# A change to a kernel

A Trainium2 kernel in raw Bass. Each change is traced through the code before it is run; then its result is given, and at the end why.

## The inputs

From the reference program:

~~~python
kernel_name = 'mk_metaformer_d1_conv_nchw512_r2_175e06'
~~~

The reference program's inputs, by name, type and shape:

~~~text
x: float32 [2, 256, 32, 32]
L0_conv_q_w1: float32 [128, 256]
L0_conv_q_g1: float32 [128]
L0_conv_q_b1: float32 [128]
L0_conv_q_w2: float32 [128, 128]
L0_conv_q_g2: float32 [128]
L0_conv_q_b2: float32 [128]
L0_conv_k_w1: float32 [128, 512]
L0_conv_k_g1: float32 [128]
L0_conv_k_b1: float32 [128]
L0_conv_k_w2: float32 [128, 128]
L0_conv_k_g2: float32 [128]
L0_conv_k_b2: float32 [128]
L0_conv_v_w: float32 [128, 512]
L0_conv_v_g: float32 [128]
L0_conv_v_b: float32 [128]
L0_conv_o_w: float32 [256, 128]
L0_conv_o_g: float32 [256]
L0_conv_o_b: float32 [256]
L0_ffn_Wg: float32 [256, 8]
L0_ffn_W1: float32 [8, 256, 1024]
L0_ffn_b1: float32 [8, 1024]
L0_ffn_W2: float32 [8, 1024, 256]
L0_ffn_b2: float32 [8, 256]
~~~

## The kernel

This version passes the check below. Parts that the changes do not touch are left out, as marked.

~~~python
from contextlib import ExitStack
import concourse.bass as bass
from concourse import mybir
F32 = mybir.dt.float32
F32R = mybir.dt.float32r
I32 = mybir.dt.int32
U32 = mybir.dt.uint32
ALU = mybir.AluOpType
ACT = mybir.ActivationFunctionType
AX = mybir.AxisListType
P = 128
B, C, N = 2, 256, 1024
TC = 128
KC = C // P
TOK = B * N
NBLK = TOK // P
UNIT = 512
UNITS = TOK // UNIT
BLKU = UNIT // P
E, H = 8, 1024
HJ = H // P
MBLK = TOK // P
LEAST = 4
BLOCKS = 2 * TOK // P + LEAST * E
TMAX = BLOCKS // 2
WIDE = 3
NQ = -(-(BLOCKS + E + MBLK) // WIDE) * WIDE
TILE = WIDE * P
HALF = NBLK // 2
ROW = C + E
RING = 4
WCOLS = KC * H + HJ * C
PIECE = WCOLS // HJ
SCALE = float(TC) ** -0.5
CHAN_EPS, TOK_EPS, GATE_EPS = 1e-6, 1e-5, 1e-6
def metaformer_kernel(nc, x_cn_d, x_tok_d, q1_d, q2_d, k1_d, k2_d, v_d, o_d, aff_d, og_d, ob_d,
                      wg_d, w1_d, b1_d, w2_d, b2_d, out_d):
    ctx = ExitStack()
    with ctx:
        def sb(name, shape, dt=F32, stack=ctx):
            return stack.enter_context(nc.sbuf_tensor(name, shape, dt))
        def sem(name):
            return ctx.enter_context(nc.semaphore(name))
        xs_d = nc.dram_tensor("xn_rows", (TOK, ROW), F32, kind="Internal").ap()
# ... lines 45 to 57 left out
        b1t = sb("b1t", [P, E * HJ])
        x1 = sb("x1", [P, NBLK, C])
        xn2 = sb("xn2", [P, NBLK, ROW])
        w_raw0 = sb("w_raw0", [P, WCOLS])
# ... lines 62 to 65 left out
        with ExitStack() as s:
            x_cn = sb("x_cn", [P, KC, TOK], stack=s)
            sq = [sb(f"sq{i}", [P, KC, UNIT], stack=s) for i in range(2)]
            std = sb("std", [P, UNITS, UNIT], stack=s)
# ... lines 70 to 80 left out
            og = sb("og", [P, C], stack=s)
            w_og = sb("w_og", [P, C], stack=s)
        with ExitStack() as s:
            pt_hi = [sb(f"pt_hi{i}", [P, N // P, UNIT], F32R, s) for i in range(2)]
            pt_lo = [sb(f"pt_lo{i}", [P, N // P, UNIT], F32R, s) for i in range(2)]
        s_w = ctx.enter_context(ExitStack())
        w_hi = [sb(f"w_hi{i}", [P, WCOLS], F32R, s_w) for i in range(2)]
        w_lo = [sb(f"w_lo{i}", [P, WCOLS], F32R, s_w) for i in range(2)]
        with ExitStack() as s:
            qk = [[sb(f"{n}{b}", [P, N], F32R, s) for n in ("q_hi", "q_lo", "k_hi", "k_lo")] for b in range(B)]
            vt = [[sb(f"{n}{b}", [P, N // P, TC], F32R, s) for n in ("vt_hi", "vt_lo")] for b in range(B)]
            prob = [sb(f"prob{i}", [P, N], stack=s) for i in range(2)]
        with ExitStack() as s:
            hot_r = sb("hot_r", [P, 2, HALF, P], F32R, s)
            hot_q = sb("hot_q", [P, 2, HALF, P], F32R, s)
        s_t = ctx.enter_context(ExitStack())
        h_raw = [sb(f"h_raw{i}", [P, TILE], stack=s_t) for i in range(RING)]
        h_hi = sb("h_hi", [P, HJ, TILE], F32R, s_t)
        h_lo = sb("h_lo", [P, HJ, TILE], F32R, s_t)
        x_hi = sb("x_hi", [P, KC, TILE], F32R, s_t)
        x_lo = sb("x_lo", [P, KC, TILE], F32R, s_t)
        b2b = sb("b2b", [P, E * C], stack=s_t)
        pad = sb("pad", [P, 4 * TOK + 2 * NBLK * TC + 2 * N - (RING + 2 * HJ + 2 * KC) * TILE - E * C], stack=s_t)
        score_next = sb("score_next", [P, WIDE, E])
        score = sb("score", [P, WIDE, E])
        s_y = ExitStack()
        with s_y:
            ctx_hi = sb("ctx_hi", [P, UNIT], F32R, s_y)
            ctx_lo = sb("ctx_lo", [P, UNIT], F32R, s_y)
            o_tmp = sb("o_tmp", [P, 2, C], stack=s_y)
            wo_hi = sb("wo_hi", [P, C], F32R, s_y)
            wo_lo = sb("wo_lo", [P, C], F32R, s_y)
            ob = sb("ob", [P, C], stack=s_y)
        s_y2 = ctx.enter_context(ExitStack())
        y_sum = sb("y_sum", [P, WIDE, C], stack=s_y2)
        y_out = sb("y_out", [P, WIDE, C], stack=s_y2)
        xg = sb("xg", [P, WIDE, ROW], stack=s_y2)
        gmax = sb("gmax", [P, B, KC])
        gsum = sb("gsum", [P, B, KC])
        gdot = sb("gdot", [P, B, KC])
        gvec = sb("gvec", [P, B, KC])
        kbias = sb("kbias", [P, B])
        vbias = sb("vbias", [P, B])
        rmax = sb("rmax", [P, NBLK])
        rneg = sb("rneg", [P, NBLK])
        rsum = sb("rsum", [P, NBLK])
        rinv = sb("rinv", [P, NBLK])
# ... lines 128 to 168 left out
        row_out = sb("row_out", [P, NQ], U32)
        idx_in = sb("idx_in", [P, WIDE], U32)
        idx_out = sb("idx_out", [P, WIDE], U32)
        banks = ctx.enter_context(nc.psum_tensor("banks", [P, 8, 512], F32))
        x_loaded = [sem(f"x_loaded{u}") for u in range(UNITS)]
        conv_loaded = sem("conv_loaded")
        xtok_loaded = sem("xtok_loaded")
        bias_loaded = sem("bias_loaded")
        w_loaded = [sem(f"w_loaded{i}") for i in range(2)]
        consts_made = sem("consts_made")
        pool_step = sem("pool_step")
        dve_step = sem("dve_step")
# ... lines 181 to 211 left out
        x1_ready = sem("x1_ready")
# ... lines 213 to 220 left out
        sel_ready = sem("sel_ready")
        rank_ready = sem("rank_ready")
        rank_taken = sem("rank_taken")
        hot_ready = sem("hot_ready")
        inv_ready = sem("inv_ready")
        inv_taken = sem("inv_taken")
        starts_ready = sem("starts_ready")
        table_step = sem("table_step")
        slots_ready = sem("slots_ready")
        xs_stored = sem("xs_stored")
        x1_stored = sem("x1_stored")
        x_gathered = sem("x_gathered")
        idx_in_set = sem("idx_in_set")
        idx_out_set = sem("idx_out_set")
        xg_turned = sem("xg_turned")
        xhi_done = sem("xhi_done")
        x_split = sem("x_split")
        l1_ready = sem("l1_ready")
        gelu_done = sem("gelu_done")
        h_hi_done = sem("h_hi_done")
        h_split = sem("h_split")
        l2_done = sem("l2_done")
        y_taken = sem("y_taken")
        y_ready = sem("y_ready")
        scores_kept = sem("scores_kept")
        score_moved = sem("score_moved")
        y_added = sem("y_added")
        y_free = sem("y_free")
        gathers_begun = sem("gathers_begun")
        adds_begun = sem("adds_begun")
        whi_done = sem("whi_done")
        w_split = sem("w_split")
        block = ctx.enter_context(nc.Block())
        PROJ = []
        for b in range(B):
            u, w = 2 * b, 2 * b + 1
            PROJ += [("q1", u), ("q1", w), ("q2", u), ("q2", w), ("k1", u), ("v", u), ("k1", w),
                     ("v", w), ("k2", u), ("k2", w)]
        AT = {item: n for n, item in enumerate(PROJ)}
        GROUPS = NBLK // BLKU
        XT_STEP = [4 * (i // 2) + 11 + i % 2 for i in range(NBLK // 2)]
        XT_BANK = [7] * 6 + [0, 1]
        STEPS = XT_STEP[-1] + 1
        LG_STEP, LG_BANK = (17, STEPS), (7, 2)
        RANK_STEP, RANK_BANK = (19, STEPS), (7, 3)
        INV_STEP, INV_BANK = (21, STEPS), (7, 4)
        def expert_range(eng, e):
            t0 = eng.value_load(starts[0:1, 0, e:e + 1], min_val=0, max_val=TMAX)
            t1 = eng.value_load(starts[0:1, 0, e + 1:e + 2], min_val=2, max_val=TMAX)
            odd0 = eng.value_load(starts[0:1, 1, e:e + 1], min_val=0, max_val=E)
            odd1 = eng.value_load(starts[0:1, 1, e + 1:e + 2], min_val=0, max_val=E)
            odd = eng.value_load(starts[0:1, 2, e:e + 1], min_val=0, max_val=1)
            return t0, t1, odd0, odd1, odd
        def load_expert(sp, e):
            raw = w_raw[e % 2]
            sp.dma_start(raw[:, 0:KC * H].rearrange("p (k h) -> p k h", k=KC),
                         w1_d[e].rearrange("(k p) h -> p k h", p=P)).then_inc(w_loaded[e % 2], 16)
            sp.dma_start(raw[:, KC * H:].rearrange("p (j d) -> p j d", j=HJ),
                         w2_d[e].rearrange("(j p) d -> p j d", p=P)).then_inc(w_loaded[e % 2], 16)
        @block.sync
        def _(sp):
            for u in range(UNITS):
                b, h = divmod(u, 2)
                sp.dma_start(x_cn[:, :, u * UNIT:(u + 1) * UNIT],
                             x_cn_d[b, :, h * UNIT:(h + 1) * UNIT].rearrange("(k p) n -> p k n", p=P)
                             ).then_inc(x_loaded[u], 16)
            for dst, src in ((w_q1, q1_d), (w_k1, k1_d), (w_v, v_d), (w_g, wg_d)):
                sp.dma_start(dst[:, :, :], src.rearrange("(k p) o -> p k o", p=P)).then_inc(conv_loaded, 16)
            for dst, src in ((w_q2, q2_d), (w_k2, k2_d), (w_o, o_d), (aff, aff_d),
                             (og, og_d.partition_broadcast(P)), (ob, ob_d.partition_broadcast(P))):
                sp.dma_start(dst[:, :], src).then_inc(conv_loaded, 16)
            sp.dma_start(x1[:, :, :], x_tok_d.rearrange("(i p) c -> p i c", p=P)).then_inc(xtok_loaded, 16)
            sp.dma_start(b1t[:, :], b1_d).then_inc(bias_loaded, 16)
            load_expert(sp, 0)
            sp.wait_ge(pv_ready, GROUPS)
            sp.dma_start(b2b[:, :], b2_d.partition_broadcast(P)).then_inc(bias_loaded, 16)
            def store_rows(half):
                sp.wait_ge(xn2_ready, HALF * (half + 1))
                sp.wait_ge(scores_ready, half + 1)
                sp.dma_start(xs_d[half * HALF * P:(half + 1) * HALF * P, :].rearrange("(i p) c -> p i c", p=P),
                             xn2[:, half * HALF:(half + 1) * HALF, :]).then_inc(xs_stored, 16)
            store_rows(0)
            sp.wait_ge(x1_ready, NBLK)
            sp.dma_start(out_d[0:TOK, :].rearrange("(i p) c -> p i c", p=P), x1[:, :, :]).then_inc(x1_stored, 16)
            sp.dma_start(out_d[TOK:TOK + TILE, :].rearrange("(i p) c -> p i c", p=P),
                         x1[:, 0:WIDE, :]).then_inc(x1_stored, 16)
            store_rows(1)
            sp.wait_ge(lg_ready, 2)
            load_expert(sp, 1)
            for e in range(2, E):
                sp.wait_ge(w_split, HJ * (e - 1))
                load_expert(sp, e)
        @block.gpsimd
        def _(pool):
            pool.memset(ident[:, :], 0.0).then_inc(pool_step, 1)
            pool.memset(below[:, :], -1.0).then_inc(pool_step, 1)
            pool.memset(avg[:, :], 1.0 / C).then_inc(consts_made, 1)
            pool.memset(ones[:, :], 1.0).then_inc(consts_made, 1)
            pool.memset(eps_c[:, :], CHAN_EPS).then_inc(consts_made, 1)
            pool.wait_ge(pool_step, 2)
            pool.affine_select(out=ident[:, :], in_=ident[:, :], compare_op=ALU.not_equal, fill=1.0, base=0,
                               pattern=[[-1, P]], channel_multiplier=1).then_inc(consts_made, 1)
            pool.affine_select(out=below[:, :], in_=below[:, :], compare_op=ALU.is_ge, fill=0.0, base=0,
                               pattern=[[-1, P]], channel_multiplier=1).then_inc(consts_made, 1)
            io = dict(allow_small_or_imprecise_dtypes=True)
            pool.iota(iota_r[:, :], [[1, P]], base=0, channel_multiplier=0, **io).then_inc(consts_made, 1)
            pool.iota(iota_e[:, :], [[1, E]], base=0, channel_multiplier=0, **io).then_inc(consts_made, 1)
            pool.iota(iota_blk[:, :, :], [[0, E], [P, MBLK]], base=0, channel_multiplier=0, **io
                      ).then_inc(consts_made, 1)
            pool.memset(seg[:, :, :], 1.0).then_inc(pool_step, 1)
            pool.wait_ge(pool_step, 3)
            pool.memset(seg[:, :, 0:1], 0.0).then_inc(consts_made, 1)
            pool.iota(run[0][:, :], [[TOK, E]], base=0, channel_multiplier=0, **io).then_inc(consts_made, 1)
            pool.memset(slot_id[:, :], 0.0).then_inc(consts_made, 1)
            pool.iota(token_id[:, :], [[P, NBLK]], base=1, channel_multiplier=1, **io).then_inc(consts_made, 1)
            pool.iota(spare_row[:, :].rearrange("p (a w) -> p a w", w=WIDE),
                      [[0, NQ // WIDE], [P, WIDE]], base=TOK + 1, channel_multiplier=1, **io).then_inc(consts_made, 1)
            pool.wait_ge(pv_ready, GROUPS)
            pool.wait_ge(w_loaded[0], 32)
            for k in range(HJ):
                c = slice(k * PIECE, (k + 1) * PIECE)
                pool.tensor_copy(w_hi[0][:, c], w_raw[0][:, c]).then_inc(whi_done, 1)
                pool.wait_ge(whi_done, k + 1)
                pool.tensor_tensor(w_lo[0][:, c], w_raw[0][:, c], w_hi[0][:, c].bitcast(F32),
                                   ALU.subtract).then_inc(w_split, 1)
            def gather(n, block):
                pool.tensor_copy(idx_in[:, :], row_in[:, bass.ds(block, WIDE)]).then_inc(idx_in_set, 1)
                pool.wait_ge(idx_in_set, n + 1)
                pool.sem_inc(gathers_begun, 1)
                for i in range(WIDE):
                    pool.indirect_dma_start(xg[:, i, :], None, xs_d,
                                            bass.IndirectOffsetOnAxis(ap=idx_in[:, i:i + 1], axis=0)
                                            ).then_inc(x_gathered, 16)
            pool.wait_ge(starts_ready, 1)
            pool.wait_ge(slots_ready, 1)
            pool.wait_ge(xs_stored, 32)
            gather(0, 0)
            pool.wait_ge(x1_stored, 32)
            def tile(t, block, width):
                pool.wait_ge(xg_turned, t + 1)
                pool.wait_ge(scores_kept, t + 1)
                pool.wait_ge(x_gathered, (t + 1) * (16 * WIDE))
                gather(t + 1, block + width)
                pool.tensor_copy(idx_out[:, :], row_out[:, bass.ds(block, WIDE)]).then_inc(idx_out_set, 1)
                pool.wait_ge(idx_out_set, t + 1)
                pool.wait_ge(y_ready, t + 1)
                pool.sem_inc(adds_begun, 1)
                for i in range(width):
                    pool.indirect_dma_start(out_d, bass.IndirectOffsetOnAxis(ap=idx_out[:, i:i + 1], axis=0),
                                            y_out[:, i, :], None, compute_op=ALU.add).then_inc(y_added, 16)
                pool.wait_ge(y_added, (block + width) * 16)
                pool.sem_inc(y_free, 1)
            pool.sem_inc(y_free, 1)
            for e in range(E):
                t0, t1, odd0, odd1, odd = expert_range(pool, e)
                with pool.If(odd):
                    tile(t0, t0 * 2 + odd0, WIDE)
                with pool.Else():
                    tile(t0, t0 * 2 + odd0, 2)
                with pool.Fori(t0 + 1, t1) as t:
                    tile(t, t * 2 + odd1, 2)
            t1 = pool.value_load(starts[0:1, 0, E:E + 1], min_val=2, max_val=TMAX)
            pool.wait_ge(x_gathered, (t1 + 1) * (16 * WIDE))
        @block.scalar
        def _(act):
            act.wait_ge(consts_made, 13)
            act.wait_ge(conv_loaded, 16 * 10)
            for u in range(UNITS):
                act.wait_ge(centred, u + 1)
                if u >= 2:
                    act.wait_ge(var_ready, u - 1)
                act.activation(sq[u % 2][:, :, :], x_cn[:, :, u * UNIT:(u + 1) * UNIT], ACT.Square
                               ).then_inc(sq_ready, 1)
            for u in range(UNITS):
                act.wait_ge(var_ready, u + 1)
                act.activation(std[:, u, :], banks[:, 4 + u, :], ACT.Sqrt, bias=eps_c[:, :]).then_inc(std_ready, 1)
            def take(kind, u):
                n = AT[kind, u]
                b = u // 2
                act.wait_ge(proj_ready, n + 1)
                if u >= 2:
                    if kind in ("q1", "k1"):
                        act.wait_ge(proj_ready, AT[kind[0] + "2", u - 2] + 1)
                    elif kind == "v":
                        act.wait_ge(vt_ready, u - 1)
                    else:
# ... lines 407 to 412 left out
            def vt_high(u):
                act.wait_ge(vt_ready, u + 1)
                act.activation(vt[u // 2][0][:, u % 2 * BLKU:(u % 2 + 1) * BLKU, :],
                               banks[:, 5 + u % 2, :].rearrange("p (i c) -> p i c", i=BLKU), ACT.Copy
                               ).then_inc(vt_hi_done, 1)
# ... lines 418 to 436 left out
            def exp_row(r):
                act.wait_ge(rmax_ready, r + 1)
                if r >= 2:
                    act.wait_ge(t_ready, 2 * (r - 1))
                act.activation(prob[r % 2][:, :].rearrange("p (h m) -> p h m", h=2),
                               banks[:, 2 * (r % 2):2 * (r % 2) + 2, :], ACT.Exp, bias=rneg[:, r:r + 1], scale=SCALE,
                               accum_out=rsum[:, r:r + 1]).then_inc(exp_done, 1)
            def pt_high(r, h):
                g, i = divmod(r, BLKU)
                act.wait_ge(t_ready, 2 * r + h + 1)
                if g >= 2:
                    act.wait_ge(pv_ready, g - 1)
                act.activation(pt_hi[g % 2][:, 4 * h:4 * h + 4, i * P:(i + 1) * P],
                               banks[:, 4 + h, :].rearrange("p (m n) -> p m n", m=4), ACT.Copy
                               ).then_inc(pt_hi_done, 1)
            act.wait_ge(k_split, UNITS)
            def ctx_high(g):
                act.wait_ge(pv_ready, g + 1)
                if g:
                    act.wait_ge(o_ready, 2 * g)
                act.activation(ctx_hi[:, :], banks[:, 6, :], ACT.Copy).then_inc(ctx_hi_done, 1)
            def token_norm(g):
                act.wait_ge(nmr_ready, g + 1)
                for i in range(g * BLKU, (g + 1) * BLKU):
                    act.activation(xn2[:, i, 0:C], x1[:, i, :], ACT.Identity, bias=nmr[:, i:i + 1],
                                   scale=rstd_i[:, i:i + 1].bitcast(F32)).then_inc(xn2_ready, 1)
            def xt_copy(i):
                act.wait_ge(xt_ready, i + 1)
                act.activation(xt2[:, 2 * i:2 * i + 2, :, :],
                               banks[:, XT_BANK[i], :].rearrange("p (i k n) -> p i k n", i=2, k=KC), ACT.Copy
                               ).then_inc(xt_copied, 1)
            def gate_exp(half):
                act.wait_ge(shifted, half + 1)
                act.activation(gate[:, :, :], lg[:, :, :], ACT.Exp).then_inc(expd, 1)
# ... lines 471 to 485 left out
            def x_high(n):
                act.wait_ge(xg_turned, n + 1)
                act.activation(x_hi[:, :, :], banks[:, 6:8, 0:TILE], ACT.Copy
                               ).then_inc(xhi_done, 1)
            def tile(t, e, width, split):
                w = width * P
                for j in range(HJ):
                    act.wait_ge(l1_ready, t * HJ + (j + 1))
                    act.wait_ge(h_split, t * HJ + (j + 1))
                    act.activation(h_raw[j % RING][:, 0:w], banks[:, j % RING, 0:w], ACT.Gelu,
                                   bias=b1t[:, e * HJ + j:e * HJ + j + 1]).then_inc(gelu_done, 1)
                    if split and e + 1 < E:
                        if j == 0:
                            act.wait_ge(w_loaded[(e + 1) % 2], 32 * ((e + 1) // 2 + 1))
                            act.wait_ge(l2_done, t * HJ + HJ)
                        c = slice(j * PIECE, (j + 1) * PIECE)
                        act.activation(w_hi[(e + 1) % 2][:, c], w_raw[(e + 1) % 2][:, c], ACT.Copy
                                       ).then_inc(whi_done, 1)
                x_high(t + 1)
            act.sem_inc(gelu_done, RING)
            x_high(0)
            act.wait_ge(bias_loaded, 32)
            act.wait_ge(starts_ready, 1)
            for e in range(E):
                t0, t1, _, _, odd = expert_range(act, e)
                with act.If(odd):
                    tile(t0, e, WIDE, True)
                with act.Else():
                    tile(t0, e, 2, True)
                with act.Fori(t0 + 1, t1) as t:
                    tile(t, e, 2, False)
        @block.vector
        def _(dve):
            steps = [0]
            def then(ins):
                steps[0] += 1
                ins.then_inc(dve_step, 1)
                dve.wait_ge(dve_step, steps[0])
# ... lines 524 to 530 left out
            def norm(u):
                c = x_cn[:, :, u * UNIT:(u + 1) * UNIT]
                dve.wait_ge(std_ready, u + 1)
                then(dve.reciprocal(std[:, u, :], std[:, u, :]))
                dve.tensor_tensor(c, c, std[:, u:u + 1, :].broadcast_to([P, KC, UNIT]), ALU.mult
                                  ).then_inc(normed, 1)
            def global_max(b):
                dve.wait_ge(normed, 2 * b + 2)
                then(dve.tensor_reduce(gmax[:, b, :], x_cn[:, :, b * N:(b + 1) * N], AX.X, ALU.max))
                dve.tensor_scalar(gmax[:, b, :], gmax[:, b, :], -1.0, None, ALU.mult).then_inc(gmax_ready, 1)
            def global_vector(b):
                dve.wait_ge(gexp_ready, KC * (b + 1))
                for k in range(KC):
                    then(dve.scalar_tensor_tensor(sq[k][:, :, :].rearrange("p h n -> p (h n)"), sq[k][:, :, :].rearrange("p h n -> p (h n)"), 1.0 / N, x_cn[:, k, b * N:(b + 1) * N],
                                                  ALU.mult, ALU.mult, accum_out=gdot[:, b, k:k + 1]))
                then(dve.reciprocal(gsum[:, b, :], gsum[:, b, :]))
                dve.tensor_tensor(gvec[:, b, :], gdot[:, b, :], gsum[:, b, :], ALU.mult).then_inc(gvec_ready, 1)
                dve.wait_ge(gproj_ready, b + 1)
                dve.tensor_scalar(kbias[:, b:b + 1], banks[:, 4, 2 * b:2 * b + 1], aff[:, 4:5], aff[:, 5:6],
                                  ALU.mult, ALU.add).then_inc(dve_step, 1)
                dve.tensor_scalar(vbias[:, b:b + 1], banks[:, 4, 2 * b + 1:2 * b + 2], aff[:, 8:9], aff[:, 9:10],
                                  ALU.mult, ALU.add).then_inc(gbias_ready, 1)
                steps[0] += 1
            def split(kind, u, raw, done):
                hi, lo = qk[u // 2][0:2] if kind == "q2" else qk[u // 2][2:4]
                dve.wait_ge(proj_out, AT[kind, u] + 1)
                c = slice(u % 2 * UNIT, (u % 2 + 1) * UNIT)
                then(dve.tensor_copy(hi[:, c], raw[u % 2][:, :]))
                dve.tensor_tensor(lo[:, c], raw[u % 2][:, :], hi[:, c].bitcast(F32), ALU.subtract).then_inc(done, 1)
            def vt_low(u):
                dve.wait_ge(vt_hi_done, u + 1)
                c = slice(u % 2 * BLKU, (u % 2 + 1) * BLKU)
                hi, lo = vt[u // 2]
                dve.tensor_tensor(lo[:, c, :], banks[:, 5 + u % 2, :].rearrange("p (i c) -> p i c", i=BLKU),
                                  hi[:, c, :].bitcast(F32), ALU.subtract).then_inc(vt_split, 1)
# ... lines 566 to 569 left out
            norm(3)
            then(dve.tensor_tensor(w_og[:, :], w_o[:, :], og[:, :], ALU.mult))
            then(dve.tensor_copy(wo_hi[:, :], w_og[:, :]))
            dve.tensor_tensor(wo_lo[:, :], w_og[:, :], wo_hi[:, :].bitcast(F32), ALU.subtract).then_inc(wo_split, 1)
# ... lines 574 to 582 left out
            def row_max(r):
                dve.wait_ge(s_ready, r + 1)
                then(dve.tensor_reduce(rmax[:, r:r + 1], banks[:, 2 * (r % 2):2 * (r % 2) + 2, :], AX.XY, ALU.max))
                dve.tensor_scalar(rneg[:, r:r + 1], rmax[:, r:r + 1], -SCALE, None, ALU.mult).then_inc(rmax_ready, 1)
            def pt_low(r, h):
                g, i = divmod(r, BLKU)
                dve.wait_ge(pt_hi_done, 2 * r + h + 1)
                c = pt_hi[g % 2][:, 4 * h:4 * h + 4, i * P:(i + 1) * P]
                dve.tensor_tensor(pt_lo[g % 2][:, 4 * h:4 * h + 4, i * P:(i + 1) * P],
                                  banks[:, 4 + h, :].rearrange("p (m n) -> p m n", m=4), c.bitcast(F32),
                                  ALU.subtract).then_inc(pt_split, 1)
            def out_rows(g, pair):
# ... lines 595 to 598 left out
                for i in range(2):
                    k = g * BLKU + 2 * pair + i
                    ins = dve.scalar_tensor_tensor(o_tmp[:, i, :], banks[:, 7, i * C:(i + 1) * C], rinv[:, k:k + 1],
                                                   ob[:, :], ALU.mult, ALU.add)
                    if i == 0:
                        ins.then_inc(dve_step, 1)
# ... lines 605 to 609 left out
                for i in range(2):
                    k = g * BLKU + 2 * pair + i
                    dve.scalar_tensor_tensor(x1[:, k, :], o_tmp[:, i, :], 0.0, x1[:, k, :], ALU.max, ALU.add
                                             ).then_inc(x1_ready, 1)
                for i in range(2):
                    k = g * BLKU + 2 * pair + i
                    dve.wait_ge(x1_ready, k + 1)
                    dve.bn_stats(bst[:, k, :], x1[:, k, :]).then_inc(dve_step, 1)
                steps[0] += 2
                dve.wait_ge(dve_step, steps[0])
# ... lines 620 to 624 left out
            def inverse_std(g):
                c = slice(g * BLKU, (g + 1) * BLKU)
                y = rstd_i[:, c].bitcast(F32)
                then(dve.tensor_scalar(rv[:, c], mv[:, c, 1], TOK_EPS, None, ALU.add))
                dve.tensor_scalar(rhv[:, c], rv[:, c], -0.5, None, ALU.mult).then_inc(dve_step, 1)
                steps[0] += 1
                then(dve.tensor_scalar(ri0[:, c], rv[:, c].bitcast(I32), 1, None, ALU.logical_shift_right))
                then(dve.tensor_scalar(rstd_i[:, c], ri0[:, c], -1.0, float(0x5F3759DF), ALU.mult, ALU.add))
                for _ in range(3):
                    then(dve.tensor_tensor(rt[:, c], y, rhv[:, c], ALU.mult))
                    then(dve.tensor_tensor(rt[:, c], rt[:, c], y, ALU.mult))
                    then(dve.scalar_tensor_tensor(y, rt[:, c], 1.5, y, ALU.add, ALU.mult))
                dve.scalar_tensor_tensor(nmr[:, c], mv[:, c, 0], -1.0, y, ALU.mult, ALU.mult).then_inc(nmr_ready, 1)
            spread = [P, HALF, E]
            spread2 = [P, 2, HALF, E]
            def route_gates(half):
# ... lines 641 to 648 left out
                then(dve.tensor_tensor(gate[:, :, :], gate[:, :, :], g1[:, :].unsqueeze(2).broadcast_to(spread),
                                       ALU.mult))
                for i in range(HALF):
                    dve.max(top8[:, i, :], gate[:, i, :]).then_inc(dve_step, 1)
# ... lines 653 to 663 left out
                then(dve.tensor_tensor(g1[:, :], top8[:, :, 0], top8[:, :, 1], ALU.add))
                then(dve.tensor_scalar(g1[:, :], g1[:, :], GATE_EPS, None, ALU.add))
                then(dve.reciprocal(g1[:, :], g1[:, :]))
                then(dve.tensor_tensor(topg[:, :, :], top8[:, :, 0:2].rearrange("p i k -> p k i"),
                                       g1[:, :].unsqueeze(1).broadcast_to([P, 2, HALF]), ALU.mult))
                then(dve.tensor_tensor(scored[:, :, :, :], hot_e[:, :, :, :],
                                       topg[:, :, :].unsqueeze(3).broadcast_to(spread2), ALU.mult))
                dve.tensor_tensor(xn2[:, half * HALF:(half + 1) * HALF, C:], scored[:, 0, :, :], scored[:, 1, :, :],
                                  ALU.add).then_inc(scores_ready, 1)
            def route_ranks(half):
                dve.wait_ge(rank_ready, half + 1)
                bank = banks[:, RANK_BANK[half], :]
                then(dve.tensor_tensor_scan(incl[:, :, :].rearrange("p e i -> p (e i)"),
                                            seg[:, :, :].rearrange("p e i -> p (e i)"), bank[:, E * HALF:2 * E * HALF],
                                            0.0, ALU.mult, ALU.add))
                then(dve.tensor_tensor(incl[:, :, :], incl[:, :, :], run[half][:, :].unsqueeze(2)
                                       .broadcast_to([P, E, HALF]), ALU.add))
# ... lines 681 to 685 left out
                then(dve.tensor_tensor(pos3[:, :, :, :], hot_e[:, :, :, :],
                                       rank[:, :, :].rearrange("p e i -> p i e").unsqueeze(1).broadcast_to(spread2),
                                       ALU.mult))
                then(dve.tensor_reduce(posf[:, :, :], pos3[:, :, :, :], AX.X, ALU.add))
                then(dve.tensor_copy(posi[:, :, :], posf[:, :, :]))
                then(dve.tensor_scalar(qi[:, :, :], posi[:, :, :], 7, None, ALU.logical_shift_right))
                then(dve.tensor_scalar(ri[:, :, :], posi[:, :, :], P - 1, None, ALU.bitwise_and))
                then(dve.tensor_copy(qf[:, :, :], qi[:, :, :]))
                then(dve.tensor_copy(rf[:, :, :], ri[:, :, :]))
                if half:
                    dve.wait_ge(inv_ready, half)
                for k in range(2):
                    for i in range(HALF):
                        b = half * HALF + i
                        dve.tensor_scalar(hot_r[:, k, i, :], iota_r[:, :], rf[:, k, i:i + 1], None, ALU.is_equal
                                          ).then_inc(hot_ready, 1)
                        dve.tensor_scalar(hot_q[:, k, i, :], iota_r[:, :], qf[:, k, i:i + 1], token_id[:, b:b + 1],
                                          ALU.is_equal, ALU.mult).then_inc(hot_ready, 1)
            def take_inverse(half):
                dve.wait_ge(inv_ready, half + 1)
                flat = slot_local[:, :, :].rearrange("p e m -> p (e m)")
                if half == 0:
                    dve.tensor_copy(flat, banks[:, INV_BANK[0], 0:P]).then_inc(inv_taken, 1)
                else:
                    dve.wait_ge(inv_taken, 1)
                    dve.tensor_tensor(flat, flat, banks[:, INV_BANK[1], 0:P], ALU.add).then_inc(inv_taken, 1)
            dve.wait_ge(xtok_loaded, 16)
            for step in range(STEPS):
                if step < NBLK:
                    row_max(step)
                if 1 <= step <= NBLK:
                    pt_low(step - 1, 0)
                    pt_low(step - 1, 1)
                if step >= 8 and step % 4 == 0 and step // 4 - 2 < GROUPS:
                    g = step // 4 - 2
                    dve.wait_ge(ctx_hi_done, g + 1)
                    dve.tensor_tensor(ctx_lo[:, :], banks[:, 6, :], ctx_hi[:, :].bitcast(F32),
                                      ALU.subtract).then_inc(ctx_split, 1)
                if step == LG_STEP[0]:
                    route_gates(0)
                if step == RANK_STEP[0]:
                    route_ranks(0)
                if step == INV_STEP[0]:
                    take_inverse(0)
                if step >= 9 and step % 4 in (1, 2) and step // 4 - 2 < GROUPS:
                    out_rows(step // 4 - 2, step % 4 - 1)
                    if step % 4 == 2:
                        inverse_std(step // 4 - 2)
            route_gates(1)
            route_ranks(1)
            then(dve.tensor_tensor(count[:, :], run[2][:, :], run[0][:, :], ALU.subtract))
            then(dve.tensor_tensor(over[:, :, :], count[:, :].unsqueeze(2).broadcast_to([P, E, MBLK]),
                                   iota_blk[:, :, :], ALU.is_gt))
            then(dve.tensor_reduce(blocks[:, :], over[:, :, :], AX.X, ALU.add))
            then(dve.tensor_scalar(blocks_i[:, :], blocks[:, :], float(LEAST), None, ALU.max))
            then(dve.tensor_scalar(parts_i[:, 0, :], blocks_i[:, :], 1, None, ALU.logical_shift_right))
            then(dve.tensor_scalar(parts_i[:, 1, :], blocks_i[:, :], 1, None, ALU.bitwise_and))
            then(dve.tensor_copy(parts[:, :, :], parts_i[:, :, :]))
            pa, pb = parts, parts_b
            for sh in (1, 2, 4):
                then(dve.tensor_copy(pb[:, :, 0:sh], pa[:, :, 0:sh]))
                then(dve.tensor_tensor(pb[:, :, sh:], pa[:, :, sh:], pa[:, :, :E - sh], ALU.add))
                pa, pb = pb, pa
            then(dve.memset(starts[0:1, :, :], 0))
            then(dve.tensor_copy(starts[0:1, 2, 0:E], parts_i[0:1, 1, :]))
            dve.tensor_copy(starts[0:1, 0:2, 1:], pa[0:1, :, :]).then_inc(starts_ready, 1)
            dve.wait_ge(starts_ready, 1)
            take_inverse(1)
            dve.wait_ge(inv_taken, 2)
            for e in range(E):
                t0 = dve.value_load(starts[0:1, 0, e:e + 1], min_val=0, max_val=TMAX)
                odd0 = dve.value_load(starts[0:1, 1, e:e + 1], min_val=0, max_val=E)
                dve.tensor_copy(slot_id[:, bass.ds(t0 * 2 + odd0, MBLK)], slot_local[:, e, :]).then_inc(table_step, 1)
                dve.wait_ge(table_step, e + 1)
            then(dve.tensor_scalar(row_f[:, :], slot_id[:, :], -1.0, 0.0, ALU.add, ALU.max))
            then(dve.tensor_copy(row_in[:, :], row_f[:, :]))
            then(dve.scalar_tensor_tensor(empty[:, :], slot_id[:, :], 0.0, spare_row[:, :], ALU.is_equal, ALU.mult))
            then(dve.scalar_tensor_tensor(row_f[:, :], slot_id[:, :], -1.0, empty[:, :], ALU.add, ALU.add))
            dve.tensor_copy(row_out[:, :], row_f[:, :]).then_inc(slots_ready, 1)
            def x_low(n):
                dve.wait_ge(xhi_done, n + 1)
                dve.tensor_tensor(x_lo[:, :, :], banks[:, 6:8, 0:TILE], x_hi[:, :, :].bitcast(F32),
                                  ALU.subtract).then_inc(x_split, 1)
            def tile_scores(n):
                dve.wait_ge(x_gathered, (n + 1) * (16 * WIDE))
                dve.wait_ge(score_moved, n)
                dve.tensor_copy(score_next[:, :, :], xg[:, :, C:]).then_inc(scores_kept, 1)
            def move_scores(n):
                dve.wait_ge(scores_kept, n + 1)
                dve.tensor_copy(score[:, :, :], score_next[:, :, :]).then_inc(score_moved, 1)
            def tile(t, e, width, split):
                w = width * P
                for j in range(HJ):
                    dve.wait_ge(gelu_done, t * HJ + (j + 1 + RING))
                    dve.wait_ge(l2_done, t * HJ + (j + 1))
                    dve.tensor_copy(h_hi[:, j, 0:w], h_raw[j % RING][:, 0:w]).then_inc(h_hi_done, 1)
                    dve.wait_ge(h_hi_done, t * HJ + (j + 1))
                    dve.tensor_tensor(h_lo[:, j, 0:w], h_raw[j % RING][:, 0:w], h_hi[:, j, 0:w].bitcast(F32),
                                      ALU.subtract).then_inc(h_split, 1)
                    if split and e + 1 < E:
                        c = slice(j * PIECE, (j + 1) * PIECE)
                        dve.wait_ge(whi_done, HJ * (e + 1) + j + 1)
                        dve.tensor_tensor(w_lo[(e + 1) % 2][:, c], w_raw[(e + 1) % 2][:, c],
                                          w_hi[(e + 1) % 2][:, c].bitcast(F32), ALU.subtract).then_inc(w_split, 1)
                tile_scores(t + 1)
                x_low(t + 1)
                dve.wait_ge(l2_done, t * HJ + 2 * HJ)
                for i in range(width):
                    ins = dve.tensor_tensor(y_sum[:, i, :], banks[:, 4 + i % 2, i // 2 * C:(i // 2 + 1) * C],
                                            b2b[:, e * C:(e + 1) * C], ALU.add)
                ins.then_inc(y_taken, 1)
                dve.wait_ge(y_free, t + 1)
                dve.wait_ge(y_taken, t + 2)
                dve.wait_ge(score_moved, t + 1)
                for i in range(width):
                    ins = dve.tensor_scalar(y_out[:, i, :], y_sum[:, i, :], score[:, i, e:e + 1], None, ALU.mult)
                ins.then_inc(y_ready, 1)
                dve.wait_ge(y_ready, t + 1)
                move_scores(t + 1)
            dve.sem_inc(h_split, RING)
            dve.sem_inc(y_taken, 1)
            dve.wait_ge(x_gathered, 16 * WIDE)
            dve.tensor_copy(score_next[:, :, :], xg[:, :, C:]).then_inc(scores_kept, 1)
            move_scores(0)
            x_low(0)
            dve.wait_ge(bias_loaded, 32)
            for e in range(E):
                t0, t1, _, _, odd = expert_range(dve, e)
                with dve.If(odd):
                    tile(t0, e, WIDE, True)
                with dve.Else():
                    tile(t0, e, 2, True)
                with dve.Fori(t0 + 1, t1) as t:
                    tile(t, e, 2, False)
        @block.tensor
        def _(pe):
            def product3(out, a_hi, a_lo, b_hi, b_lo, start, stop):
                pe.matmul(out, a_hi, b_hi, start=start, stop=False)
                pe.matmul(out, a_hi, b_lo, start=False, stop=False)
                return pe.matmul(out, a_lo, b_hi, start=False, stop=stop)
            pe.wait_ge(consts_made, 13)
            for u in range(UNITS):
                pe.wait_ge(x_loaded[u], 16)
                for k in range(KC):
                    ins = pe.matmul(banks[:, u, :], avg[:, :], x_cn[:, k, u * UNIT:(u + 1) * UNIT],
                                    start=k == 0, stop=k == KC - 1)
                ins.then_inc(mean_ready, 1)
# ... lines 833 to 855 left out
            def project_global(b):
                pe.wait_ge(gvec_ready, b + 1)
                if b:
                    pe.wait_ge(gbias_ready, b)
                else:
                    pe.wait_ge(std_ready, 1)
                for i, w in enumerate((w_k1, w_v)):
                    for k in range(KC):
                        ins = pe.matmul(banks[:, 4, 2 * b + i:2 * b + i + 1], w[:, k, :], gvec[:, b, k:k + 1],
                                        start=k == 0, stop=k == KC - 1)
                ins.then_inc(gproj_ready, 1)
            def turn_v(u):
                pe.wait_ge(proj_out, AT["v", u] + 1)
                if u >= 2:
                    pe.wait_ge(vt_split, u - 1)
                else:
                    pe.wait_ge(std_ready, UNITS)
                for i in range(BLKU):
                    ins = pe.transpose(banks[:, 5 + u % 2, i * P:(i + 1) * P], vr[u % 2][:, i * P:(i + 1) * P],
                                       ident[:, :])
                ins.then_inc(vt_ready, 1)
# ... lines 877 to 901 left out
            def turn(r):
                pe.wait_ge(exp_done, r + 1)
                for h in range(2):
                    if r:
                        pe.wait_ge(pt_split, 2 * (r - 1) + h + 1)
                    for m in range(4):
                        ins = pe.transpose(banks[:, 4 + h, m * P:(m + 1) * P],
                                           prob[r % 2][:, (4 * h + m) * P:(4 * h + m + 1) * P], ident[:, :])
                    ins.then_inc(t_ready, 1)
            def context(g, quarter):
                if quarter == 0:
                    pe.wait_ge(pt_split, 2 * BLKU * (g + 1))
                    if g:
                        pe.wait_ge(ctx_split, g)
                v_hi, v_lo = vt[g // 2]
                for m in (2 * quarter, 2 * quarter + 1):
                    ins = product3(banks[:, 6, :], v_hi[:, m, :], v_lo[:, m, :],
                                   pt_hi[g % 2][:, m, :], pt_lo[g % 2][:, m, :], m == 0, m == 7)
                if quarter == 3:
                    ins.then_inc(pv_ready, 1)
# ... lines 922 to 950 left out
            def logits(half):
                pe.wait_ge(xt_copied, HALF // 2 * (half + 1))
                for i in range(HALF):
                    for k in range(KC):
                        ins = pe.matmul(banks[:, LG_BANK[half], i * E:(i + 1) * E], xt2[:, half * HALF + i, k, :],
                                        w_g[:, k, :], start=k == 0, stop=k == KC - 1)
                ins.then_inc(lg_ready, 1)
            def ranks(half):
                pe.wait_ge(sel_ready, half + 1)
                if half == 0:
                    pe.wait_ge(o_taken, 6)
                chosen = sel[:, :, :].rearrange("p e i -> p (e i)")
                bank = banks[:, RANK_BANK[half], :]
                pe.matmul(bank[:, 0:E * HALF], below[:, :], chosen, start=True, stop=True)
                pe.matmul(bank[:, E * HALF:2 * E * HALF], ones[:, :], chosen, start=True, stop=True
                          ).then_inc(rank_ready, 1)
            def inverse(half):
                if half == 0:
                    pe.wait_ge(xt_copied, 6)
                for m in range(2 * HALF):
                    k, i = divmod(m, HALF)
                    pe.wait_ge(hot_ready, 2 * (2 * HALF * half + m + 1))
                    ins = pe.matmul(banks[:, INV_BANK[half], 0:P], hot_r[:, k, i, :], hot_q[:, k, i, :],
                                    start=m == 0, stop=m == 2 * HALF - 1)
                ins.then_inc(inv_ready, 1)
# ... lines 976 to 999 left out
            def turn_x(n):
                pe.wait_ge(x_gathered, (n + 1) * (16 * WIDE))
                for i in range(WIDE):
                    for k in range(KC):
                        ins = pe.transpose(banks[:, 6 + k, i * P:(i + 1) * P], xg[:, i, k * P:(k + 1) * P],
                                           ident[:, :])
                ins.then_inc(xg_turned, 1)
            def layer1(t, e, j, width):
                pe.wait_ge(gelu_done, t * HJ + (j + 1))
                w = width * P
                for k in range(KC):
                    c = slice(k * H + j * P, k * H + (j + 1) * P)
                    ins = product3(banks[:, j % RING, 0:w], w_hi[e % 2][:, c], w_lo[e % 2][:, c], x_hi[:, k, 0:w],
                                   x_lo[:, k, 0:w], k == 0, k == KC - 1)
                ins.then_inc(l1_ready, 1)
            def layer2(t, e, j, width):
                pe.wait_ge(h_split, t * HJ + (j + 1 + RING))
                if j == 0:
                    pe.wait_ge(y_taken, t + 1)
                c = slice(KC * H + j * C, KC * H + (j + 1) * C)
                for i in range(width):
                    r = slice(i * P, (i + 1) * P)
                    out = banks[:, 4 + i % 2, i // 2 * C:(i // 2 + 1) * C]
                    pe.matmul(out, h_hi[:, j, r], w_hi[e % 2][:, c], start=j == 0 and i < 2, stop=False,
                              skip_group_check=width == WIDE)
                    pe.matmul(out, h_hi[:, j, r], w_lo[e % 2][:, c], start=False, stop=False,
                              skip_group_check=width == WIDE)
                    ins = pe.matmul(out, h_lo[:, j, r], w_hi[e % 2][:, c], start=False, stop=j == HJ - 1,
                                    skip_group_check=width == WIDE)
                ins.then_inc(l2_done, 1)
            def tile(t, e, width):
                pe.wait_ge(x_split, t + 1)
                for j in range(RING):
                    layer1(t, e, j, width)
                for j in range(RING, HJ):
                    layer2(t, e, j - RING, width)
                    layer1(t, e, j, width)
                turn_x(t + 1)
                for j in range(HJ - RING, HJ):
                    layer2(t, e, j, width)
            pe.sem_inc(l2_done, HJ)
            turn_x(0)
            pe.wait_ge(starts_ready, 1)
            for e in range(E):
                t0, t1, _, _, odd = expert_range(pe, e)
                pe.wait_ge(w_split, HJ * (e + 1))
                with pe.If(odd):
                    tile(t0, e, WIDE)
                with pe.Else():
                    tile(t0, e, 2)
                with pe.Fori(t0 + 1, t1) as t:
                    tile(t, e, 2)
def kernel(**inputs):
    import numpy as np
# ... lines 1054 to 1058 left out
    cn = np.ascontiguousarray(x.reshape(B, C, N))
    tok = np.ascontiguousarray(cn.transpose(0, 2, 1).reshape(TOK, C))
    aff = np.stack([a[n] for n in ("q_g1", "q_b1", "q_g2", "q_b2", "k_g1", "k_b1", "k_g2", "k_b2", "v_g", "v_b")],
                   axis=1)
# ... lines 1063 to 1069 left out
    args = [nc.dram_tensor(k, v.shape, mybir.dt.from_np(v.dtype), kind="ExternalInput").ap()
            for k, v in arrays.items()]
    out = nc.dram_tensor("out_rows", (TOK + TILE, C), F32, kind="ExternalOutput").ap()
    metaformer_kernel(nc, *args, out)
    rows = run_bass_kernel_spmd(nc, [arrays], core_ids=[0]).results[0]["out_rows"][:TOK]
    return np.ascontiguousarray(rows.reshape(B, N, C).transpose(0, 2, 1)).reshape(shape)
~~~

## The check

Each version is built for the chip and then run in the instruction-level simulator with its race detector on. The run must end, and the outputs must be finite and agree with the reference within bounds. A version can fail by a data race, a semaphore race, a deadlock, NaN or inf, wrong values, a read of memory that it has not written, or a refusal by the build. The simulator fills memory that was never written with NaN and refuses most reads of bytes that still belong to an earlier tile.

## Change 1, to the kernel above

~~~diff
--- before.py
+++ after.py
@@ -101,7 +101,6 @@
         x_lo = sb("x_lo", [P, KC, TILE], F32R, s_t)
         b2b = sb("b2b", [P, E * C], stack=s_t)
         pad = sb("pad", [P, 4 * TOK + 2 * NBLK * TC + 2 * N - (RING + 2 * HJ + 2 * KC) * TILE - E * C], stack=s_t)
-        score_next = sb("score_next", [P, WIDE, E])
         score = sb("score", [P, WIDE, E])
         s_y = ExitStack()
         with s_y:
@@ -241,12 +240,12 @@
         h_split = sem("h_split")
         l2_done = sem("l2_done")
         y_taken = sem("y_taken")
-        y_ready = sem("y_ready")
+        y_weighted = sem("y_weighted")
         scores_kept = sem("scores_kept")
-        score_moved = sem("score_moved")
         y_added = sem("y_added")
-        y_free = sem("y_free")
         gathers_begun = sem("gathers_begun")
+        scores_begun = sem("scores_begun")
+        weights_begun = sem("weights_begun")
         adds_begun = sem("adds_begun")
         whi_done = sem("whi_done")
         w_split = sem("w_split")
@@ -302,8 +301,6 @@
             store_rows(0)
             sp.wait_ge(x1_ready, NBLK)
             sp.dma_start(out_d[0:TOK, :].rearrange("(i p) c -> p i c", p=P), x1[:, :, :]).then_inc(x1_stored, 16)
-            sp.dma_start(out_d[TOK:TOK + TILE, :].rearrange("(i p) c -> p i c", p=P),
-                         x1[:, 0:WIDE, :]).then_inc(x1_stored, 16)
             store_rows(1)
             sp.wait_ge(lg_ready, 2)
             load_expert(sp, 1)
@@ -335,6 +332,9 @@
             pool.iota(token_id[:, :], [[P, NBLK]], base=1, channel_multiplier=1, **io).then_inc(consts_made, 1)
             pool.iota(spare_row[:, :].rearrange("p (a w) -> p a w", w=WIDE),
                       [[0, NQ // WIDE], [P, WIDE]], base=TOK + 1, channel_multiplier=1, **io).then_inc(consts_made, 1)
+            pool.wait_ge(xtok_loaded, 16)
+            pool.dma_start(out_d[TOK:TOK + TILE, :].rearrange("(i p) c -> p i c", p=P),
+                           x1[:, 0:WIDE, :]).then_inc(y_added, 16)
             pool.wait_ge(pv_ready, GROUPS)
             pool.wait_ge(w_loaded[0], 32)
             for k in range(HJ):
@@ -355,31 +355,39 @@
             pool.wait_ge(slots_ready, 1)
             pool.wait_ge(xs_stored, 32)
             gather(0, 0)
-            pool.wait_ge(x1_stored, 32)
-            def tile(t, block, width):
+            pool.wait_ge(x1_stored, 16)
+            def tile(t, e, block, width):
+                pool.wait_ge(x_gathered, (t + 1) * (16 * WIDE))
+                pool.sem_inc(scores_begun, 1)
+                pool.tensor_copy(score[:, :, :], xg[:, :, C:]).then_inc(scores_kept, 1)
+                pool.wait_ge(scores_kept, t + 1)
                 pool.wait_ge(xg_turned, t + 1)
-                pool.wait_ge(scores_kept, t + 1)
-                pool.wait_ge(x_gathered, (t + 1) * (16 * WIDE))
                 gather(t + 1, block + width)
+                pool.wait_ge(y_added, block * 16 + 16)
                 pool.tensor_copy(idx_out[:, :], row_out[:, bass.ds(block, WIDE)]).then_inc(idx_out_set, 1)
                 pool.wait_ge(idx_out_set, t + 1)
-                pool.wait_ge(y_ready, t + 1)
+                pool.wait_ge(y_taken, t + 2)
+                pool.sem_inc(weights_begun, 1)
+                for i in range(width):
+                    ins = pool.tensor_scalar(y_out[:, i, :], y_sum[:, i, :], score[:, i, e:e + 1], None, ALU.mult)
+                ins.then_inc(y_weighted, 1)
+                pool.wait_ge(y_weighted, t + 2)
                 pool.sem_inc(adds_begun, 1)
                 for i in range(width):
                     pool.indirect_dma_start(out_d, bass.IndirectOffsetOnAxis(ap=idx_out[:, i:i + 1], axis=0),
                                             y_out[:, i, :], None, compute_op=ALU.add).then_inc(y_added, 16)
-                pool.wait_ge(y_added, (block + width) * 16)
-                pool.sem_inc(y_free, 1)
-            pool.sem_inc(y_free, 1)
+            pool.sem_inc(y_weighted, 1)
             for e in range(E):
                 t0, t1, odd0, odd1, odd = expert_range(pool, e)
                 with pool.If(odd):
-                    tile(t0, t0 * 2 + odd0, WIDE)
+                    tile(t0, e, t0 * 2 + odd0, WIDE)
                 with pool.Else():
-                    tile(t0, t0 * 2 + odd0, 2)
+                    tile(t0, e, t0 * 2 + odd0, 2)
                 with pool.Fori(t0 + 1, t1) as t:
-                    tile(t, t * 2 + odd1, 2)
+                    tile(t, e, t * 2 + odd1, 2)
+            odd1 = pool.value_load(starts[0:1, 1, E:E + 1], min_val=0, max_val=E)
             t1 = pool.value_load(starts[0:1, 0, E:E + 1], min_val=2, max_val=TMAX)
+            pool.wait_ge(y_added, t1 * 32 + odd1 * 16 + 16)
             pool.wait_ge(x_gathered, (t1 + 1) * (16 * WIDE))
         @block.scalar
         def _(act):
@@ -766,13 +774,6 @@
                 dve.wait_ge(xhi_done, n + 1)
                 dve.tensor_tensor(x_lo[:, :, :], banks[:, 6:8, 0:TILE], x_hi[:, :, :].bitcast(F32),
                                   ALU.subtract).then_inc(x_split, 1)
-            def tile_scores(n):
-                dve.wait_ge(x_gathered, (n + 1) * (16 * WIDE))
-                dve.wait_ge(score_moved, n)
-                dve.tensor_copy(score_next[:, :, :], xg[:, :, C:]).then_inc(scores_kept, 1)
-            def move_scores(n):
-                dve.wait_ge(scores_kept, n + 1)
-                dve.tensor_copy(score[:, :, :], score_next[:, :, :]).then_inc(score_moved, 1)
             def tile(t, e, width, split):
                 w = width * P
                 for j in range(HJ):
@@ -787,26 +788,15 @@
                         dve.wait_ge(whi_done, HJ * (e + 1) + j + 1)
                         dve.tensor_tensor(w_lo[(e + 1) % 2][:, c], w_raw[(e + 1) % 2][:, c],
                                           w_hi[(e + 1) % 2][:, c].bitcast(F32), ALU.subtract).then_inc(w_split, 1)
-                tile_scores(t + 1)
                 x_low(t + 1)
                 dve.wait_ge(l2_done, t * HJ + 2 * HJ)
+                dve.wait_ge(y_weighted, t + 1)
                 for i in range(width):
                     ins = dve.tensor_tensor(y_sum[:, i, :], banks[:, 4 + i % 2, i // 2 * C:(i // 2 + 1) * C],
                                             b2b[:, e * C:(e + 1) * C], ALU.add)
                 ins.then_inc(y_taken, 1)
-                dve.wait_ge(y_free, t + 1)
-                dve.wait_ge(y_taken, t + 2)
-                dve.wait_ge(score_moved, t + 1)
-                for i in range(width):
-                    ins = dve.tensor_scalar(y_out[:, i, :], y_sum[:, i, :], score[:, i, e:e + 1], None, ALU.mult)
-                ins.then_inc(y_ready, 1)
-                dve.wait_ge(y_ready, t + 1)
-                move_scores(t + 1)
             dve.sem_inc(h_split, RING)
             dve.sem_inc(y_taken, 1)
-            dve.wait_ge(x_gathered, 16 * WIDE)
-            dve.tensor_copy(score_next[:, :, :], xg[:, :, C:]).then_inc(scores_kept, 1)
-            move_scores(0)
             x_low(0)
             dve.wait_ge(bias_loaded, 32)
             for e in range(E):
~~~

### Trace

1. The diff, in order.
- SBUF: `score_next` goes; `score` moves down 96 bytes per partition.
- Semaphores: `y_ready`, `score_moved` and `y_free` go; `y_weighted`, `scores_begun` and `weights_begun` come.
- SP: the store of `x1[:, 0:WIDE, :]` to the spare rows of `out_d` goes.
- Pool prologue: that store comes back after `pool.wait_ge(xtok_loaded, 16)`, counted on `y_added`.
- Pool tile: a copy from `xg` to `score`, a `y_added` wait moved ahead, and the weighting of `y_sum` into `y_out`. `x1_stored` is awaited at 16.
- Pool tail: a final `y_added` wait.
- DVE: the score copies and the weighting go; a wait on `y_weighted` comes before `y_sum`.

2. Layout. Does the moved `score` meet an overlaid buffer? The attention stack holds 8·1024 + 4·1024 + 2·1024 = 14336 words. The `s_t` stack is padded to 4·2048 + 2·16·128 + 2·1024 = 14336 words. `score` therefore starts just past both, and `s_y` and `s_y2` still start together. No new overlap arises, and space shrinks.

3. Operands. `pool.tensor_scalar` reads `y_sum` and a `[P, 1]` fp32 slice of `score`, and writes `y_out`, all in SBUF. `pool.tensor_copy` also uses SBUF only. The Trainium skill's GPSIMD page bars only PSUM, so nothing here is illegal for that reason.

4. Scores. At t=0 Pool waits `x_gathered` at 48 (three DMAs of 16), copies `xg[:, :, C:]`, then waits `scores_kept` at 1. `gather(1, ...)` follows that and `xg_turned` at 1, so both readers of `xg` have finished. At t=1 the copy overwrites `score`; tile 0's weighting read it, but Pool passed `pool.wait_ge(y_weighted, 2)` in tile 0. Each first read of `score` follows its own copy. At the last tile the extra gather is awaited by the final `x_gathered` wait. Closed.

5. `y_sum` and `y_weighted`. Pool's `sem_inc` makes `y_weighted` 1. DVE at t=0 waits for 1, writes `y_sum`, and takes `y_taken` from 1 to 2. Pool waits for 2, weights, and makes `y_weighted` 2. DVE at t=1 needs 2, so it cannot overwrite `y_sum` too soon. At middle tile t=5 the values are 6 for DVE, 7 for `y_taken`, 7 after weighting. Only the last of two or three Pool instructions increments: each core runs its share in order and the last completes when all eight have finished, so its count covers the earlier ones. No circular wait appears: Pool's gather for t+1 needs `xg_turned` at t+2 only in the following tile, while PE's `turn_x(t + 1)` needs just that gather.

6. `y_out` and `y_added`. Could an early increment from a later DMA meet a wait? Total issued before tile t is 16 for the spare store plus 16 per block. At block 0 the wait is 16, the store alone. If the first tile has width 3, the next waits 3·16+16 = 64, exactly all issued. With width 2 it is 48. Every wait demands the whole issued count before another DMA is issued, so no partial count is ambiguous. The last wait, `t1 * 32 + odd1 * 16 + 16`, equals 16·(2·t1 + odd1) + 16, all of them. Accumulates never overlap, and none touches the spare rows before their store has landed.

7. `x1_stored`. One SP DMA of 16 now increments it and Pool waits for 16. That covers rows 0 to 2047, which the adds target. Spare rows are 2048 to 2431, disjoint from it. Closed.

8. The relocated store. Its source is `x1[:, 0:WIDE, :]`, i.e. chunks 0, 1, 2 in SBUF. The writer before it is the `x_tok_d` load, ordered by `pool.wait_ge(xtok_loaded, 16)`. Who writes these bytes next? DVE, in `out_rows`:
`dve.scalar_tensor_tensor(x1[:, k, :], o_tmp[:, i, :], 0.0, x1[:, k, :], ALU.max, ALU.add).then_inc(x1_ready, 1)`.
At step 9, g=0 and pair=0 give k=0 and 1. At step 10, pair=1 gives k=2 and 3. Chunks 0, 1 and 2 are rewritten in place.

9. Does anything order the store's read before those writes? The removed SP store followed `sp.wait_ge(x1_ready, NBLK)`, 16, after every such write. The new one has as its only completion signal `y_added`. Its waiters are on Pool: first `pool.wait_ge(y_added, block * 16 + 16)` in tile 0, long after `slots_ready`, hence after all of DVE's `x1` writes. DVE's printed lines wait on `xtok_loaded`, `s_ready`, `pt_hi_done`, `ctx_hi_done` and the like, never on `y_added`.

10. Is there an indirect chain? Pool increments `consts_made` before issuing the store. After it, Pool waits `pv_ready` at 4 and signals `whi_done` and `w_split`. Those later signals show at most that the DMA was issued; the Trainium skill's DMA page says the completion semaphore is the available ordering, with all data landed only at the full 16. `pv_ready` runs from PE to Pool and gives DVE nothing about the store. No chain exists.

11. Left-out lines of `out_rows` (595 to 598, 605 to 609, 620 to 624) are unchanged. Before the change `y_added` rose only in Pool tiles, which follow `slots_ready` and so all of `out_rows`; a positive wait on it there would have hung the passing kernel. They cannot hold the missing edge.

12. Weighing. The spare rows' values are discarded, since only `[:TOK]` is returned, so either content gives correct numbers. The store probably finishes early in time, yet its read and DVE's writes at steps 9 and 10 remain unordered on every schedule. Semaphore counts, scores, `y_sum`, `y_out` and progress all close. The forecast is a data race on `x1` chunks 0 to 2, DMA read against DVE write. The remaining doubt is whether the detector judges order by waits or by simulated time.

Verdict before the run: it fails with a data race (chance of passing: 8 in 100).

### Result

The version failed with a data race.

~~~text
RaceCondition: Single-core race (core 0)
WRITE(x1) without proper synchronization with prior op READ(x1) that updates y_added to 16, but this WRITE only waited on y_added >= 0. The prior op is SDMA packets on SWDGE queue 0 (qPoolDynamic) engines 0,1,2,3,4,5,6,7,8,9,10,11,12,13,14,15 (#0 on engine 0).
Prior Instruction I-124 :  PL DMACopy wait:S[xtok_loaded]>=16 out=[dt.float32@out_rows_set+524288:[[256, 128], [32768, 3], [1, 256]]] in=[dt.float32@x1_set:[[4096, 128], [256, 3], [1, 256]]] queue=qPoolDynamic mode=Copy oob_is_err=True cce_op=AluOpType.bypass single_packet=False ant_dge_precooked=False  update:S[y_added]+=16
Current Instruction I-4213 : DVE TensorScalarPtr wait:S[dve_step]>=36 out=[dt.float32@x1_set:[[4096, 128], [1, 256]]] in=[dt.float32@o_tmp_set:[[512, 128], [1, 256]], 0, dt.float32@x1_set:[[4096, 128], [1, 256]]] op0=AluOpType.max reverse0=False op1=AluOpType.add reverse1=False apply_transpose=False is_tensor_scalar_addr=False is_scalar_tensor_tensor=True is_tensor_tensor_scan=False negate_second_output=False  update:S[x1_ready]++1
~~~

## Trying a fix

Steps 8 to 10 found this fault: I-124 is the relocated spare-row store, reading `x1` and counted on `y_added` to 16; I-4213 is `out_rows` rewriting `x1`, with `y_added >= 0`. DVE needs that completion before its loop; this keeps the early Pool store.

~~~diff
--- before.py
+++ after.py
@@ -719,4 +719,5 @@
                     dve.tensor_tensor(flat, flat, banks[:, INV_BANK[1], 0:P], ALU.add).then_inc(inv_taken, 1)
             dve.wait_ge(xtok_loaded, 16)
+            dve.wait_ge(y_added, 16)
             for step in range(STEPS):
                 if step < NBLK:
~~~

DVE now passes 16 on `y_added` before any `out_rows` write, so the store's read has ended. The store needs only `xtok_loaded` and Pool's own prologue, so no circular wait arises. The next `y_added` increments follow `slots_ready`, which DVE signals after this wait, so they cannot disturb its count. No space changes. The remaining risk is a second fault in the moved score or weighting code, whose counts closed in steps 4 to 6. Chance of passing: 90 in 100.

The patched version passed the check.

The pass confirms that a DVE wait for the store's full count removes the race, and shows no second fault behind it; the patched version was not run on a chip. The patch cures the fault. "DVE needs that completion before its loop" asks too much: the first `x1` write comes at step 9, so a wait just before the `out_rows` call would also do. The patch also orders DVE's steps 0 to 8 after the store, which the fault does not require.

## Why change 1 failed

The deciding rule, given by the Trainium skill's DMA page, is that a DMA may be taken to have finished with its bytes once its full completion count has been awaited; the message shows that DVE had waited only on `y_added >= 0`, and nothing else here orders the write after the read. Before the change `sp.wait_ge(x1_ready, NBLK)` put the store after all 16 writes. The unordered pair exists on a chip too, but the late read could alter only rows from `TOK` on, and the code returns `[:TOK]`, so by the code the result would not be harmed (not run).

The trace in hindsight. The forecast was right, by the right cause: steps 8 to 10 decided it. Step 5 is false where it says "Pool's gather for t+1 needs `xg_turned` at t+2 only in the following tile": `gather(t + 1, ...)` stands in tile t after `xg_turned` at t+1. Step 6 is false in "before another DMA is issued" and "Accumulates never overlap": a tile issues two or three adds with no wait between them; only the adds of different tiles are kept apart. Neither touches the finding. Step 11 treats left-out lines but rests on printed ones. The result settles step 12's doubt: the checker asks for a wait. The pass of the patched version supports the closings of steps 2 to 7 in the simulator.

To carry over. When a DMA that reads a buffer is moved ahead of in-place writes to that buffer, check that the writing engine waits, directly or through a chain, for that DMA's full completion count.
